# A change to a kernel

A Trainium2 kernel in raw Bass for eight cores. Each change is traced through the code before it is run; then its result is given, and at the end why.

## The inputs

From the reference program:

~~~python
kernel_name = 'mk_seq_postln_d1_jaxref_2048_d12554'
def setup_inputs(seed: int = 0):
    np.random.seed(seed)
    _w = jnp.asarray
    def _L0_attn_setup():
        import jax, jax.numpy as jnp
        import numpy as np
        B, S, H = (4, 2048, 2048)
        key = jax.random.key(seed)
        k1, k2, k3 = jax.random.split(key, 3)
        xav_qkv = float(np.sqrt(6.0 / (H + 3 * H)))
        xav_out = float(np.sqrt(6.0 / (H + H)))
        return {'hidden_states': jax.random.normal(k1, (B, S, H), dtype=jnp.float32), 'w_qkv': jax.random.uniform(k2, (3 * H, H), minval=-xav_qkv, maxval=xav_qkv, dtype=jnp.float32), 'b_qkv': jnp.zeros((3 * H,), dtype=jnp.float32), 'w_out': jax.random.uniform(k3, (H, H), minval=-xav_out, maxval=xav_out, dtype=jnp.float32), 'b_out': jnp.zeros((H,), dtype=jnp.float32)}
    _L0_attn_in = _L0_attn_setup()
    def _L0_ffn_setup():
        import jax, jax.numpy as jnp
        import numpy as np
        BLOCK = 64
        def dequant4bit(q, scale):
            return (q.astype(jnp.float32) - 7.5) * jnp.repeat(scale, BLOCK, axis=1)
        key = jax.random.key(seed)
        ks = jax.random.split(key, 11)
        B, S, D, H, R = (4, 2048, 2048, 8192, 16)
        return {'x1': jax.random.normal(ks[0], (B, S, D), jnp.float32), 'w_up_q': jax.random.randint(ks[1], (H, D), 0, 16, dtype=jnp.int32), 'w_up_scale': jax.random.uniform(ks[2], (H, D // BLOCK), jnp.float32) * 0.02, 'b_up': jax.random.normal(ks[3], (H,), jnp.float32) * 0.01, 'w_up_lora_a': jax.random.normal(ks[4], (D, R), jnp.float32) * 0.02, 'w_up_lora_b': jax.random.normal(ks[5], (R, H), jnp.float32) * 0.02, 'w_down_q': jax.random.randint(ks[6], (D, H), 0, 16, dtype=jnp.int32), 'w_down_scale': jax.random.uniform(ks[7], (D, H // BLOCK), jnp.float32) * 0.02, 'b_down': jax.random.normal(ks[8], (D,), jnp.float32) * 0.01, 'w_down_lora_a': jax.random.normal(ks[9], (H, R), jnp.float32) * 0.02, 'w_down_lora_b': jax.random.normal(ks[10], (R, D), jnp.float32) * 0.02}
    _L0_ffn_in = _L0_ffn_setup()
    _d = {
        "L0_attn_hidden_states": _L0_attn_in["hidden_states"],
        "L0_attn_w_qkv": _L0_attn_in["w_qkv"],
        "L0_attn_b_qkv": _L0_attn_in["b_qkv"],
        "L0_attn_w_out": _L0_attn_in["w_out"],
        "L0_attn_b_out": _L0_attn_in["b_out"],
        "L0_ffn_w_up_q": _L0_ffn_in["w_up_q"],
        "L0_ffn_w_up_scale": _L0_ffn_in["w_up_scale"],
        "L0_ffn_b_up": _L0_ffn_in["b_up"],
        "L0_ffn_w_up_lora_a": _L0_ffn_in["w_up_lora_a"],
        "L0_ffn_w_up_lora_b": _L0_ffn_in["w_up_lora_b"],
        "L0_ffn_w_down_q": _L0_ffn_in["w_down_q"],
        "L0_ffn_w_down_scale": _L0_ffn_in["w_down_scale"],
        "L0_ffn_b_down": _L0_ffn_in["b_down"],
        "L0_ffn_w_down_lora_a": _L0_ffn_in["w_down_lora_a"],
        "L0_ffn_w_down_lora_b": _L0_ffn_in["w_down_lora_b"],
    }
    _x0 = _d["L0_attn_hidden_states"]
    _d["L0_attn_hidden_states"] = jax.random.normal(jax.random.fold_in(jax.random.key(seed), 1), (4, 2048, 2048), dtype=_x0.dtype)
    del _x0
    return _d
~~~

## The kernel

This version passes the check below. Parts that the changes do not touch are left out, as marked.

~~~python
import contextlib
import numpy as np
import concourse.bass as bass
import concourse.mybir as mybir
from concourse.bass_utils import run_bass_kernel_spmd
F32 = mybir.dt.float32
BF16 = mybir.dt.bfloat16
I8 = mybir.dt.int8
AF = mybir.ActivationFunctionType
ALU = mybir.AluOpType
AX = mybir.AxisListType
EPS = 1e-5
D = 2048
T = 2048
TO = 1024
FF = 8192
R = 16
DC = D // 128
NCH = 40
RING = 7
C1 = 5
N1 = 14
PARTS = ((0, C1), (C1, DC))
NU = 64
NUNIT = 4 * NU
NW = 4
NQ = 3
NL = 16
LAST = NUNIT - NL
def unit_at(p):
    base = LAST - 3 * NL
    if p < base:
        return p
    g, r = divmod(p - base, 4)
    return base + 3 * g + r if r < 3 else LAST + g
PLACE = {unit_at(p): p for p in range(NUNIT)}
def build_program():
    nc = bass.Bass("TRN2", target_bir_lowering=False)
    RSQH = float(1.0 / np.sqrt(D))
    def din(name, shape, dtype=F32):
        return nc.dram_tensor(name, shape, dtype, kind="ExternalInput")
    xq = din("xq", [DC, 128, TO])
    xo = din("xo", [DC, 128, TO])
    xn = din("xn", [8, 128, 4096])
    xres = din("xres", [TO, D])
    wq0 = din("wq0", [DC, 128, 512])
    wq1 = din("wq1", [6, 128, 4096])
    wk = din("wk", [8, 128, 4096])
# ... lines 49 to 55 left out
    tsum = din("tsum", [128, 128])
    upq = din("upq", [NU, 128, 2048], I8)
    ups = din("ups", [32, 128, 256])
    bup = din("bup", [128, NU])
    aup = din("aup", [128, DC * R])
    bupl = din("bupl", [4, R, 2048])
    dnq = din("dnq", [NU, 128, 2048], I8)
    dns = din("dns", [128, D])
    adn = din("adn", [128, NU * R])
    bdnl = din("bdnl", [R, D])
    bdn = din("bdn", [D])
    y = nc.dram_tensor("y", [TO, D], F32, kind="ExternalOutput")
    LIMIT = 212800
    ARENA = nc.bump_sbuf(LIMIT)[0]
    SIZE = {F32: 4, BF16: 2, I8: 1}
    top = [0]
    def sb(name, n, dtype, at=None):
        start = top[0] if at is None else at
        end = start + (n * SIZE[dtype] + 31) // 32 * 32
        if at is None:
            top[0] = end
        assert end <= LIMIT, f"{name} overflows sbuf ({end})"
        return nc.alloc_sbuf_tensor_at(name, [128, n], dtype, offset=ARENA + start)
    s_bq, s_bv = sb("s_bq", DC, F32), sb("s_bv", DC, F32)
    s_bk = sb("s_bk", DC, BF16)
    s_bup = sb("s_bup", NU, F32)
    s_id = sb("s_id", 128, BF16)
    s_aup = sb("s_aup", DC * R, BF16)
    s_adn = sb("s_adn", NU * R, BF16)
    s_bupl = sb("s_bupl", 2048, BF16)
    s_bdnl = sb("s_bdnl", D, BF16)
    s_sm = sb("s_sm", 128, BF16)
    s_tp = sb("s_tp", 512, BF16)
    s_t = sb("s_t", 512, BF16)
    s_eps = sb("s_eps", 1, F32)
    s_r = sb("s_r", 8, F32)
    s_m4 = sb("s_m4", 32, F32)
    s_m = sb("s_m", 8, F32)
    s_mr = sb("s_mr", 8, F32)
    s_nb = sb("s_nb", 8, F32)
    s_sum = sb("s_sum", 8, F32)
    s_rs = sb("s_rs", 8, F32)
    s_bn = sb("s_bn", 8 * 4 * 6, F32)
    s_mv = sb("s_mv", 32, F32)
    s_std = sb("s_std", 16, F32)
    s_rstd = sb("s_rstd", 16, F32)
    s_nmr = sb("s_nmr", 16, F32)
    top[0] = (top[0] + 63) // 64 * 64
    KB = 1024
    R1 = top[0]
    R2, R3, R4 = R1 + 32 * KB, R1 + 64 * KB, R1 + 96 * KB
    CH = R1 + 128 * KB
    PW = CH + RING * 8 * KB
    s_xq = sb("s_xq", DC * TO, BF16, R1)
    s_xo = sb("s_xo", DC * TO, BF16, R2)
    s_qt = sb("s_qt", DC * TO, BF16, R3)
    s_qk = sb("s_qk", DC * TO, BF16, R4)
    s_qa = [sb("s_qa", 8 * TO, F32, R4), sb("s_qa1", (N1 - 8) * TO, F32, R2)]
    s_pt = sb("s_pt", DC * TO, BF16, R3)
    s_px = sb("s_px", DC * TO, BF16, R4)
    s_ctx = sb("s_ctx", DC * TO, BF16, R1)
    s_ch = [sb(f"s_ch{i}", 4096, BF16, CH + i * 8 * KB) for i in range(RING)]
    s_p = [sb(f"s_p{i}", T, BF16, PW + i * 4 * KB) for i in range(2)]
    s_h = [sb(f"s_h{i}", D, F32, R2 + i * 8 * KB) for i in range(8)]
    s_bo = sb("s_bo", D, F32, PW)
    s_bdn = sb("s_bdn", D, F32, PW)
# ... lines 122 to 131 left out
    def cols(b, n):
        return b[:, :].rearrange("p (c o) -> p c o", o=n)
# ... lines 134 to 138 left out
    wd_v = [cols(b, 512) for b in s_w]
    ld_v = [cols(b, 512) for b in s_l]
    qu_v = [cols(b, 128) for b in s_q]
    qd_v = [cols(b, 512) for b in s_q]
# ... lines 143 to 145 left out
    def qa(G, qb):
        return s_qa[G // 8][:, G % 8 * TO + qb * 512:G % 8 * TO + qb * 512 + 512]
    def x2(u):
        return (s_x2a if u < 32 else s_x2b)[:, (u % 32) * 512:(u % 32) * 512 + 512]
    with contextlib.ExitStack() as stack:
        en = stack.enter_context
        ps = en(nc.psum_tensor("ps", [128, 4096], F32))
        def bank(b):
            return ps[:, b * 512:(b + 1) * 512]
        def bank16(b):
            return ps[:, b * 512:(b + 1) * 512].bitcast(BF16).rearrange("p (c t) -> p c t", t=128)
        def S(name):
            return en(nc.semaphore(name))
        def SS(name, n):
            return [S(f"{name}{i}") for i in range(n)]
# ... lines 161 to 167 left out
        d_ya, d_yb = S("d_ya"), S("d_yb")
# ... lines 169 to 172 left out
        pe_l1, pe_l2, pe_u, pe_w, pe_d = S("pe_l1"), S("pe_l2"), S("pe_u"), S("pe_w"), S("pe_d")
# ... lines 174 to 178 left out
        dv_rs, dv_n, dv_tr, dv_h, dv_bn, dv_mv, dv_rstd = (S(n) for n in ("dv_rs", "dv_n", "dv_tr", "dv_h", "dv_bn", "dv_mv", "dv_rstd"))
        dv_x, dv_tb, dv_q, dv_d, dv_nmr, dv_y = (S(n) for n in ("dv_x", "dv_tb", "dv_q", "dv_d", "dv_nmr", "dv_y"))
        po_b, po_d = S("po_b"), S("po_d")
        def pair(g):
            if g < 16:
                return g % 4
            return (g - 16) % 3 if g < 32 else (1, 0, 3, 2)[g % 4]
        def key_blocks(qt):
            return (0, 1, 2, 3) if qt == 1 else (2, 3, 0, 1)
        def up_bank(hf, u):
            return (4 * ((u // 4) % 2) + u % 4 + 4 * hf) % 8
        def dn_bank(hf, db, t):
            return (4 * ((db + 1) % 2) + t + 4 * hf) % 8
        def prog_pool(g):
            def chunk(k):
                if k >= RING:
                    if k - RING < 32:
                        g.wait_ge(pe_t1, max(4, 2 * (k - RING) + 2))
                    else:
                        g.wait_ge(pe_o, 8 * ((k - RING - 32) // 2 + 1))
                src = wq1[k - 2] if k < 8 else (wk, xn, wv, wo)[k // 8 - 1][k % 8]
                g.dma_start(s_ch[k % RING][:, :], src).then_inc(d_ch[k % RING], 16)
            for part, (c0, c1) in enumerate(PARTS):
# ... lines 202 to 204 left out
                for k in range(2, N1 // 2):
                    g.dma_start(s_ch[k][:, 256 * c0:256 * c1], wq1[k - 2][:, 256 * c0:256 * c1]).then_inc(d_ch[k] if part else d_wa[k - 2], 16)
            g.dma_start(s_id[:, :], ident[:, :]).then_inc(d_cc, 16)
            g.dma_start(s_bk[:, :], bk[:, :]).then_inc(d_cc, 16)
# ... lines 209 to 211 left out
            for j in range(4):
                g.dma_start(s_bupl[32 * j:32 * j + R, :], bupl[j]).then_inc(d_z, 16)
                g.dma_start(s_bdnl[32 * j:32 * j + R, :], bdnl[:, :]).then_inc(d_z, 16)
            for k in range(7, 10):
                chunk(k)
# ... lines 217 to 224 left out
            for t in range(8):
# ... lines 226 to 229 left out
                g.wait_ge(d_bo, 16)
                g.tensor_tensor(s_h[t][:, :], s_h[t][:, :], s_bo[:, :], ALU.add).then_inc(po_b, 1)
            for k in range(34, NCH):
                chunk(k)
            g.wait_ge(d_bd, 16)
            for t in range(8):
                g.wait_ge(ac_h, t + 1)
                g.tensor_tensor(s_h[t][:, :], s_h[t][:, :], s_bdn[:, :], ALU.add).then_inc(po_d, 1)
        def prog_sync(s):
            s.dma_start(s_bq[:, :], bq[:, :]).then_inc(d_c, 16)
# ... lines 240 to 242 left out
            for t in range(4):
                s.dma_start(s_h[t][:, :], xres[t * 128:(t + 1) * 128, :]).then_inc(d_xr[t], 16)
            s.wait_ge(pe_tr, 16)
            s.dma_start(s_bo[:, :], bo[:].partition_broadcast(128)).then_inc(d_bo, 16)
            s.wait_ge(pe_t0, 48)
            s.wait_ge(pe_t1, 48)
            for t in range(4, 8):
                s.dma_start(s_h[t][:, :], xres[t * 128:(t + 1) * 128, :]).then_inc(d_xr[t], 16)
            s.wait_ge(po_b, 8)
            s.dma_start(s_bdn[:, :], bdn[:].partition_broadcast(128)).then_inc(d_bd, 16)
            s.wait_ge(pe_o, 16)
            for p in range(NUNIT):
                n = unit_at(p)
                hf, i = n // 128, n % 128
                if i < NU and i % 2 == 0:
                    k = hf * 32 + i // 2
                    if k >= 2:
                        s.wait_ge(dv_q, (k - 2) // 32 * 128 + (k - 2) % 32 * 2 + 2)
                    s.dma_start(s_su[k % 2][:, :], ups[i // 2]).then_inc(d_su[k % 2], 16)
                if p >= NQ:
                    s.wait_ge(dv_q, p - NQ + 1)
                s.dma_start(s_q[p % NQ][:, :], upq[i] if i < NU else dnq[i - NU]).then_inc(d_q[p % NQ], 16)
                if 20 <= p < 28 and p % 2 == 0:
                    a = (p - 20) // 2
                    s.wait_ge(dv_tb, 4)
                    for g in range(4):
                        s.dma_start(xt_v[32 * g:32 * g + 32, :, 512 + a * 128:512 + a * 128 + 128],
                                    tb_r[32 * a:32 * a + 32, :, g, :]).then_inc(d_xt, 16)
                if p == 48:
                    s.wait_ge(po_d, 8)
                    s.dma_start(s_sd[:, :], dns[:, :]).then_inc(d_sd, 16)
            for t in range(4, 8):
                s.wait_ge(dv_y, t - 3)
                s.dma_start(y[t * 128:(t + 1) * 128, 0:1024], s_h[t][:, 0:1024]).then_inc(d_yb, 16)
            s.wait_ge(d_ya, 16 * 4)
            s.wait_ge(d_yb, 16 * 8)
        def prog_pe(t):
            def chunk_ready(k):
                t.wait_ge(d_ch[k % RING], 16 * ((k - 2) // RING + 1 if k % RING < 2 else k // RING + 1))
            def mm(b, w, x, first, last):
                return t.matmul(bank(b), w, x, start=first, stop=last)
            for part, (c0, c1) in enumerate(PARTS):
                done0, done1 = (pe_t0, pe_t1) if part else (pe_a0, pe_a1)
                for c in range(c0, c1):
                    t.wait_ge(d_x0[c], 16)
                    t.wait_ge(d_w0[c], 16)
                    for o in range(4):
                        if part and c == c0:
                            t.wait_ge(ev_a0, N1 - (N1 - 1 - o) % 4)
                            t.wait_ge(ev_a1, N1 - (N1 - 1 - o) % 4)
                        for qb in range(2):
                            m = mm(2 * o + qb, ch512[c // 8][:, c % 8, o * 128:(o + 1) * 128],
                                   xq_v[:, c, qb * 512:qb * 512 + 512], c == c0, c == c1 - 1)
                            if c == c1 - 1:
                                m.then_inc(done1 if qb else done0, 1)
                for G in range(4, N1):
                    k = G // 2
                    if part:
                        chunk_ready(k)
                        t.wait_ge(ev_t0, G - 3)
                        t.wait_ge(ev_t1, G - 3)
                    else:
                        t.wait_ge(d_wa[k - 2], 16)
                        t.wait_ge(ev_a0, G - 3)
                        t.wait_ge(ev_a1, G - 3)
                    for c in range(c0, c1):
                        for qb in range(2):
                            m = mm(2 * pair(G) + qb, ch256[k][:, c, (G % 2) * 128:(G % 2) * 128 + 128],
                                   xq_v[:, c, qb * 512:qb * 512 + 512], c == c0, c == c1 - 1)
                            if c == c1 - 1:
                                m.then_inc(done1 if qb else done0, 1)
            def tile(G, k, half, source, ready=None):
                b = 2 * pair(G)
                chunk_ready(k)
# ... lines 317 to 319 left out
                for c in range(DC):
                    if ready is not None:
                        t.wait_ge(ev_t0, ready + c + 1)
                        t.wait_ge(ev_t1, ready + c + 1)
                    for qb in range(2):
                        m = mm(b + qb, ch256[k % RING][:, c, half * 128:half * 128 + 128],
                               source[:, c, qb * 512:qb * 512 + 512], c == 0, c == DC - 1)
                        if c == DC - 1:
# ... lines 328 to 330 left out
            for G in range(16, 32):
                tile(G, G // 2, G % 2, qt_v, 0 if G == 16 else None)
                if G == 20:
                    t.wait_ge(d_cc, 16 * 5)
# ... lines 335 to 341 left out
            def transposes(qt):
                t.wait_ge(dv_n, qt + 1)
                for hb in range(2):
                    for i in range(8):
                        kc = 8 * hb + i
                        m = t.transpose(bank16(4 * (qt % 2) + hb)[:, i, :], s_p[qt % 2][:, kc * 128:(kc + 1) * 128], s_id[:, :])
                    m.then_inc(pe_tr, 1)
            t.wait_ge(d_xo, 16 * DC)
            for qt in range(8):
# ... lines 351 to 357 left out
                for i, kb in enumerate(key_blocks(qt)):
# ... lines 359 to 361 left out
                    for c in range(DC):
                        if qt == 0 and i == 0 and c == DC - 1:
                            t.wait_ge(ev_t0, 32)
                            t.wait_ge(ev_t1, 32)
                        m = mm(4 * (qt % 2) + kb, qk_v[:, c, qt * 128:(qt + 1) * 128],
                               (xq_v if kb < 2 else xo_v)[:, c, (kb % 2) * 512:(kb % 2) * 512 + 512], c == 0, c == DC - 1)
                    m.then_inc(pe_s, 1)
                if qt:
                    transposes(qt - 1)
            def px(G, qb):
                k = G // 2
                chunk_ready(k)
                t.wait_ge(ac_tr, 4 * qb + 4)
                t.wait_ge(dv_tr, 4 * qb + 4)
                for c in range(DC):
                    m = mm(2 * pair(G) + qb, ch256[k % RING][:, c, (G % 2) * 128:(G % 2) * 128 + 128],
                           pt_v[:, c, qb * 512:qb * 512 + 512], c == 0, c == DC - 1)
                m.then_inc(pe_t1 if qb else pe_t0, 1)
# ... lines 380 to 391 left out
            for G in range(48, 64):
                tile(G, G // 2, G % 2, px_v, 32 if G == 48 else None)
            def norm_transposes(i):
                t.wait_ge(ac_xb, i + 1)
                if i >= 2:
                    t.wait_ge(ac_x, i - 1)
                    t.wait_ge(dv_x, i - 1)
                for hb in range(2):
                    for j in range(8):
                        c = 8 * hb + j
                        m = t.transpose(bank16(4 + 2 * (i % 2) + hb)[:, j, :], s_xb[i % 2][:, c * 128:(c + 1) * 128], s_id[:, :])
                    m.then_inc(pe_x, 1)
            for sl in range(4):
                for i in range(8):
                    h = 8 * sl + i
                    if h < 2:
                        t.wait_ge(ev_t1 if h else ev_t0, 62)
                    elif h == 4:
                        t.wait_ge(ev_t1, 64)
                    if h >= 4:
                        t.wait_ge(dv_h, h - 3)
                    for c in range(DC):
                        if i == 0 and c % 8 == 0:
                            chunk_ready(32 + 2 * sl + c // 8)
                        if h == 0:
                            t.wait_ge(ev_t0, 48 + c + 1)
                        m = mm(h % 4, ctx_v[:, c, i * 128:(i + 1) * 128], ch512[(32 + 2 * sl + c // 8) % RING][:, c % 8, :],
                               c == 0, c == DC - 1)
                    m.then_inc(pe_o, 1)
                    if sl == 3 and 2 <= i < 6:
                        norm_transposes(i - 2)
            def low_rank_down(hf, db, i):
                mm(dn_bank(hf, db, i), s_t[32 * i:32 * i + R, i * 128:(i + 1) * 128],
                   s_bdnl[32 * i:32 * i + R, db * 512:(db + 1) * 512], False, True).then_inc(pe_d, 1)
            t.wait_ge(d_z, 16 * 8)
            for hf in range(2):
                h0 = hf * 512
                if hf:
                    t.wait_ge(d_xt, 16 * 16)
                else:
                    t.wait_ge(ac_x, 4)
                    t.wait_ge(dv_x, 4)
                t.wait_ge(dv_h, 32)
                if hf:
                    t.wait_ge(dv_d, 12)
                b1, b2 = (3 + 4 * hf) % 8, 4 * hf
                for c in range(DC):
                    j = c % 4
                    m = t.matmul(bank(b1)[32 * j:32 * j + R, :], aup_v[:, c, :], xt_v[:, c, h0:h0 + 512], start=(c < 4), stop=(c >= DC - 4))
                m.then_inc(pe_l1, 1)
                for u in range(NU):
                    n = hf * 128 + u
                    t.wait_ge(dv_q, n + 1)
                    if u == 3:
                        t.wait_ge(ac_l1, 5 * (hf + 1))
                    if u >= 8 and u % 8 < 4:
                        t.wait_ge(ac_u, hf * NU + u - 7)
                    ahead = u % 8 >= 4
                    for c in range(DC):
                        m = mm(up_bank(hf, u), wu_v[n % NW][:, c, :], xt_v[:, c, h0:h0 + 512], c == 0 and not ahead, c == DC - 1 and ahead)
                    m.then_inc(pe_w, 1)
                    if u == 1:
                        t.wait_ge(ac_l1, 5 * hf + 4)
                        mm(b1, s_sm[:, :], s_tp[:, :], True, True).then_inc(pe_l1, 1)
                    if u % 8 == 3:
                        for j in range(4):
                            t.matmul(bank(up_bank(hf, u - 3 + j)), s_bupl[32 * j:32 * j + R, (u // 4) * 128:(u // 4) * 128 + 128],
                                     s_t[32 * j:32 * j + R, :], start=False, stop=True).then_inc(pe_u, 1)
                        if u > 3:
                            t.wait_ge(ac_u, hf * NU + u - 3)
                        elif hf:
                            t.wait_ge(dv_d, 16)
                        for j in range(4):
                            t.matmul(bank(up_bank(hf, u + 1 + j)), s_bupl[32 * j:32 * j + R, (u // 4 + 1) * 128:(u // 4 + 1) * 128 + 128],
                                     s_t[32 * j:32 * j + R, :], start=True, stop=False)
                for i in range(16):
                    t.wait_ge(ac_u, hf * NU + max(57, 4 * i + 4))
                    for j in range(4):
                        m = t.matmul(bank(b2)[32 * j:32 * j + R, :], adn_v[:, 4 * i + j, :], x2(4 * i + j), start=(i == 0), stop=(i == 15))
                m.then_inc(pe_l2, 1)
                for db in range(4 if hf == 0 else 3):
                    if db == 1:
                        t.wait_ge(ac_l2, 5 * (hf + 1))
                    elif db >= 2:
                        t.wait_ge(dv_d, hf * 16 + 4 * (db - 1))
                    for ug in range(16):
                        n = hf * 128 + 64 + db * 16 + ug
                        t.wait_ge(dv_q, PLACE[n] + 1)
                        for u4 in range(4):
                            u = 4 * ug + u4
                            for i in range(4):
                                m = mm(dn_bank(hf, db, i), x2(u)[:, i * 128:(i + 1) * 128], wd_v[n % NW][:, u4, :], u == 0, False)
                        m.then_inc(pe_w, 1)
                        if db == 0 and ug == 1:
                            t.wait_ge(ac_l2, 5 * hf + 4)
                            mm(b2, s_sm[:, :], s_tp[:, :], True, True).then_inc(pe_l2, 1)
                    if db == 0:
                        t.wait_ge(ac_l2, 5 * (hf + 1))
                    for i in range(4):
                        low_rank_down(hf, db, i)
            t.wait_ge(dv_d, 24)
            for i in range(4):
                for u in range(NU):
                    if i == 0 and u % 4 == 0:
                        t.wait_ge(dv_q, PLACE[LAST + u // 4] + 1)
                    mm(dn_bank(1, 3, i), x2(u)[:, i * 128:(i + 1) * 128], ld_v[u // 4][:, u % 4, :], u == 0, False)
                low_rank_down(1, 3, i)
        def prog_act(a):
            def std(i):
                a.wait_ge(dv_mv, i + 1)
                a.activation(s_std[:, i:i + 1], s_mv[:, 2 * i + 1:2 * i + 2], AF.Sqrt, bias=s_eps[:, 0:1]).then_inc(ac_std, 1)
            def normed(i):
                a.wait_ge(dv_nmr, i + 1)
                if i >= 6:
                    a.wait_ge(dv_tb, i - 5)
                elif i >= 2:
                    a.wait_ge(pe_x, 2 * (i - 1))
                a.activation(s_xb[i % 2][:, :], s_h[i][:, :], AF.Identity, scale=s_rstd[:, i:i + 1],
                             bias=s_nmr[:, i:i + 1]).then_inc(ac_xb, 1)
            def norm_transposed(i):
                a.wait_ge(pe_x, 2 * i + 1)
                a.activation(xt_v[:, 0:8, i * 128:(i + 1) * 128], bank16(4 + 2 * (i % 2)), AF.Copy).then_inc(ac_x, 1)
            def residual(i):
                a.activation(s_h[i][:, :], s_h[i][:, :], AF.Identity, scale=s_rstd[:, i:i + 1],
                             bias=s_nmr[:, i:i + 1]).then_inc(ac_h, 1)
            def store(i, c0, done):
                a.wait_ge(dv_nmr, 9 + i)
                a.activation(s_h[i][:, c0:D], s_h[i][:, c0:D], AF.Identity, scale=s_rstd[:, 8 + i:9 + i],
                             bias=s_nmr[:, 8 + i:9 + i]).then_inc(ac_y, 1)
                a.wait_ge(ac_y, i + 1)
                a.dma_start(y[i * 128:(i + 1) * 128, c0:D], s_h[i][:, c0:D]).then_inc(done, 16)
            a.wait_ge(d_c, 16 * 3)
            a.wait_ge(dv_i, 2)
            for G in range(N1):
                a.wait_ge(pe_a0, G + 1)
                a.activation(qa(G, 0), bank(2 * pair(G)), AF.Identity, bias=s_bq[:, G:G + 1]).then_inc(ev_a0, 1)
            a.wait_ge(ev_t0, N1)
            for G in range(N1, 32):
                a.wait_ge(pe_t0, G + 1)
                if G < 16:
                    a.activation(qt_v[:, G, 0:512], bank(2 * pair(G)), AF.Identity, bias=s_bq[:, G:G + 1]).then_inc(ev_t0, 1)
                else:
                    a.activation(qk_v[:, G - 16, 0:512], bank(2 * pair(G)), AF.Copy).then_inc(ev_t0, 1)
            def transposed(qt):
                a.wait_ge(pe_tr, 2 * qt + 1)
                a.activation(pt_v[:, 0:8, qt * 128:(qt + 1) * 128], bank16(4 * (qt % 2)), AF.Copy).then_inc(ac_tr, 1)
# ... lines 538 to 548 left out
            for G in range(32, 34):
                a.wait_ge(pe_t0, G + 1)
                a.activation(px_v[:, G - 32, 0:512], bank(2 * pair(G)), AF.Copy).then_inc(ev_t0, 1)
            transposed(7)
            for G in range(34, 64):
                a.wait_ge(pe_t0, G + 1)
                if G < 48:
                    a.activation(px_v[:, G - 32, 0:512], bank(2 * pair(G)), AF.Copy).then_inc(ev_t0, 1)
                else:
                    a.activation(ctx_v[:, G - 48, 0:512], bank(2 * pair(G)), AF.Identity, bias=s_bv[:, G - 48:G - 47]).then_inc(ev_t0, 1)
            for i in range(8):
                std(i)
                if i < 4:
                    normed(i)
                if 2 <= i < 6:
                    norm_transposed(i - 2)
            for hf in range(2):
                b1, b2 = (3 + 4 * hf) % 8, 4 * hf
                a.wait_ge(pe_l1, 2 * hf + 1)
                for j in range(4):
                    a.activation(s_tp[32 * j:32 * j + R, :], bank(b1)[32 * j:32 * j + R, :], AF.Copy).then_inc(ac_l1, 1)
                if hf == 0:
                    normed(4)
                    normed(5)
                a.wait_ge(pe_l1, 2 * hf + 2)
                a.activation(s_t[:, :], bank(b1), AF.Copy).then_inc(ac_l1, 1)
                for u in range(NU):
                    if u % 8 < 4:
                        a.wait_ge(pe_u, hf * 32 + u // 8 * 4 + u % 4 + 1)
                    else:
                        a.wait_ge(pe_w, hf * 128 + u + 1)
                    if hf:
                        a.activation(x2(u).rearrange("p (t a s) -> p a t s", t=4, a=4), bank(up_bank(hf, u)).rearrange("p (a t s) -> p a t s", t=4, a=4),
                                     AF.Relu, bias=s_bup[:, u:u + 1]).then_inc(ac_u, 1)
                    else:
                        if u == 32:
                            a.wait_ge(d_xt, 16 * 16)
                        a.activation(x2(u), bank(up_bank(hf, u)), AF.Relu, bias=s_bup[:, u:u + 1]).then_inc(ac_u, 1)
                    if hf == 0 and u == 3:
                        normed(6)
                        normed(7)
                    if hf == 0 and u % 4 == 3 and 3 < u < 36:
                        residual(u // 4 - 1)
                    if hf and u == 5:
                        for i in range(4):
                            std(8 + i)
                    if hf and u == 11:
                        for i in range(4):
                            store(i, 0, d_ya)
                a.wait_ge(pe_l2, 2 * hf + 1)
                for j in range(4):
                    a.activation(s_tp[32 * j:32 * j + R, :], bank(b2)[32 * j:32 * j + R, :], AF.Copy).then_inc(ac_l2, 1)
                a.wait_ge(pe_l2, 2 * hf + 2)
                a.activation(s_t[:, :], bank(b2), AF.Copy).then_inc(ac_l2, 1)
            for i in range(4, 8):
                std(8 + i)
                store(i, 1024, d_yb)
        def prog_dve(v):
            def transposed(qt):
                v.wait_ge(pe_tr, 2 * qt + 2)
                v.tensor_copy(pt_v[:, 8:16, qt * 128:(qt + 1) * 128], bank16(4 * (qt % 2) + 1)).then_inc(dv_tr, 1)
            def dequantise(p):
                n = unit_at(p)
                hf, i = n // 128, n % 128
                v.wait_ge(d_q[p % NQ], 16 * (p // NQ + 1))
                if n >= LAST:
                    v.wait_ge(pe_w, 128 + NU)
                    if n >= LAST + 8:
                        v.wait_ge(d_ya, 16 * 4)
                elif n >= NW:
                    v.wait_ge(pe_w, n - NW + 1)
                if i < NU:
                    k = hf * 32 + i // 2
                    v.wait_ge(d_su[k % 2], 16 * (k // 2 + 1))
                    v.scalar_tensor_tensor(wu_v[n % NW], qu_v[p % NQ], 7.5,
                                           s_su[k % 2][:, (i % 2) * 128:(i % 2) * 128 + 128].unsqueeze(1).to_broadcast([128, DC, 128]),
                                           ALU.subtract, ALU.mult).then_inc(dv_q, 1)
                else:
                    db = (i - NU) // 16
                    v.wait_ge(d_sd, 16)
                    v.scalar_tensor_tensor(ld_v[n - LAST] if n >= LAST else wd_v[n % NW], qd_v[p % NQ], 7.5,
                                           s_sd[:, db * 512:(db + 1) * 512].unsqueeze(1).to_broadcast([128, 4, 512]),
                                           ALU.subtract, ALU.mult).then_inc(dv_q, 1)
            def stats(k, i, blk):
                v.bn_stats(s_bn[:, (i * 4 + blk) * 6:(i * 4 + blk) * 6 + 6], s_h[i][:, blk * 512:(blk + 1) * 512]).then_inc(dv_bn, 1)
            def moments(k, i):
                v.bn_aggr(s_mv[:, 2 * k:2 * k + 2], s_bn[:, i * 24:(i + 1) * 24]).then_inc(dv_mv, 1)
            def rstd(k):
                v.wait_ge(ac_std, k + 1)
                v.reciprocal(s_rstd[:, k:k + 1], s_std[:, k:k + 1]).then_inc(dv_rstd, 1)
            def offset(k):
                v.wait_ge(dv_rstd, k + 1)
                v.tensor_scalar(s_nmr[:, k:k + 1], s_mv[:, 2 * k:2 * k + 1], s_rstd[:, k:k + 1], -1.0,
                                ALU.mult, ALU.mult).then_inc(dv_nmr, 1)
            def norm_transposed(i):
                v.wait_ge(pe_x, 2 * i + 2)
                v.tensor_copy(xt_v[:, 8:16, i * 128:(i + 1) * 128], bank16(5 + 2 * (i % 2))).then_inc(dv_x, 1)
            def block_transposed(t):
                v.wait_ge(ac_xb, 5 + t)
                v.transpose(tb_w[:, :, t, :], s_xb[t % 2][:, :].rearrange("p (b s) -> p b s", s=32)).then_inc(dv_tb, 1)
            def second(i, c1):
                rstd(8 + i)
                offset(8 + i)
                if c1:
                    v.tensor_scalar(s_h[i][:, 0:c1], s_h[i][:, 0:c1], s_mv[:, 16 + 2 * i:17 + 2 * i], s_rstd[:, 8 + i:9 + i],
                                    ALU.subtract, ALU.mult).then_inc(dv_y, 1)
            v.memset(s_eps[:, :], EPS).then_inc(dv_i, 1)
            v.memset(s_tp[:, :], 0.0).then_inc(dv_i, 1)
            v.wait_ge(d_c, 16 * 3)
            for G in range(N1):
                v.wait_ge(pe_a1, G + 1)
                v.tensor_scalar(qa(G, 1), bank(2 * pair(G) + 1), s_bq[:, G:G + 1], None, ALU.add).then_inc(ev_a1, 1)
            for G in range(N1):
                v.wait_ge(pe_t0, G + 1)
                v.wait_ge(ev_a0, G + 1)
                v.tensor_tensor(qt_v[:, G, 0:512], bank(2 * pair(G)), qa(G, 0), ALU.add).then_inc(ev_t0, 1)
                v.wait_ge(pe_t1, G + 1)
                v.wait_ge(ev_a1, G + 1)
                v.tensor_tensor(qt_v[:, G, 512:1024], bank(2 * pair(G) + 1), qa(G, 1), ALU.add).then_inc(ev_t1, 1)
            for G in range(N1, 32):
                v.wait_ge(pe_t1, G + 1)
                if G < 16:
                    v.tensor_scalar(qt_v[:, G, 512:1024], bank(2 * pair(G) + 1), s_bq[:, G:G + 1], None, ALU.add).then_inc(ev_t1, 1)
                else:
                    v.tensor_copy(qk_v[:, G - 16, 512:1024], bank(2 * pair(G) + 1)).then_inc(ev_t1, 1)
            v.wait_ge(pe_r, 1)
            v.tensor_copy(s_r[:, :], ps[:, 7 * 512:7 * 512 + 8]).then_inc(dv_r, 1)
            for qt in range(8):
                b = 4 * (qt % 2)
                for i, kb in enumerate(key_blocks(qt)):
                    v.wait_ge(pe_s, 4 * qt + i + 1)
                    v.reduce_max(s_m4[:, 4 * qt + i:4 * qt + i + 1], bank(b + kb), AX.X).then_inc(dv_m4, 1)
                v.wait_ge(dv_m4, 4 * qt + 4)
                v.reduce_max(s_m[:, qt:qt + 1], s_m4[:, 4 * qt:4 * qt + 4], AX.X).then_inc(dv_m, 1)
                v.wait_ge(dv_r, 1)
                v.wait_ge(dv_m, qt + 1)
                v.tensor_tensor(s_mr[:, qt:qt + 1], s_m[:, qt:qt + 1], s_r[:, qt:qt + 1], ALU.add).then_inc(dv_mr, 1)
                v.wait_ge(dv_mr, qt + 1)
                v.tensor_scalar(s_nb[:, qt:qt + 1], s_r[:, qt:qt + 1], s_mr[:, qt:qt + 1], RSQH,
                                ALU.subtract, ALU.mult).then_inc(dv_nb, 1)
                if qt:
                    transposed(qt - 1)
                v.wait_ge(ac_exp, qt + 1)
                v.reciprocal(s_rs[:, qt:qt + 1], s_sum[:, qt:qt + 1]).then_inc(dv_rs, 1)
                v.wait_ge(dv_rs, qt + 1)
                v.tensor_scalar(s_p[qt % 2][:, :], s_p[qt % 2][:, :], s_rs[:, qt:qt + 1], None, ALU.mult).then_inc(dv_n, 1)
            transposed(7)
            for G in range(32, 64):
                v.wait_ge(pe_t1, G + 1)
                if G < 48:
                    v.tensor_copy(px_v[:, G - 32, 512:1024], bank(2 * pair(G) + 1)).then_inc(ev_t1, 1)
                else:
                    v.tensor_scalar(ctx_v[:, G - 48, 512:1024], bank(2 * pair(G) + 1), s_bv[:, G - 48:G - 47], None,
                                    ALU.add).then_inc(ev_t1, 1)
            for sl in range(4):
                for i in range(8):
                    h = 8 * sl + i
                    v.wait_ge(pe_o, h + 1)
                    if sl == 0:
                        v.wait_ge(po_b, i + 1)
                    hb = s_h[i][:, sl * 512:(sl + 1) * 512]
                    v.tensor_tensor(hb, bank(h % 4), hb, ALU.add).then_inc(dv_h, 1)
                    v.wait_ge(dv_h, h + 1)
                    stats(h, i, sl)
                    if sl == 2 and i % 2:
                        dequantise(i // 2)
                    if sl == 3:
                        v.wait_ge(dv_bn, h + 1)
                        moments(i, i)
                        rstd(i)
                        offset(i)
                        if 2 <= i < 6:
                            norm_transposed(i - 2)
            def block_end(hf, db, j):
                i, k = 4 * hf + j, hf * 16 + db * 4 + j
                v.wait_ge(pe_d, k + 1)
                v.wait_ge(po_d, i + 1)
                hb = s_h[i][:, db * 512:(db + 1) * 512]
                v.tensor_tensor(hb, bank(dn_bank(hf, db, j)), hb, ALU.add).then_inc(dv_d, 1)
                v.wait_ge(dv_d, k + 1)
                stats(32 + k, i, db)
                if db == 3:
                    v.wait_ge(dv_bn, 32 + k + 1)
                    moments(8 + i, i)
            for p in range(NW, NUNIT):
                dequantise(p)
                if p in (NW + 3, NW + 4, NW + 8, NW + 9):
                    block_transposed((NW + 3, NW + 4, NW + 8, NW + 9).index(p))
                n = unit_at(p) - 3
                hf, i = n // 128, n % 128
                if n < LAST - 3 and i >= NU and i % 16 == 15:
                    for j in range(4):
                        block_end(hf, (i - NU) // 16, j)
                if p == 128 + 10:
                    for j in range(4):
                        second(j, 0)
            for j in range(4):
                block_end(1, 2, j)
            for j in range(4):
                block_end(1, 3, j)
                second(4 + j, 1024)
        with nc.Block() as blk:
            blk.gpsimd(prog_pool)
            blk.sync(prog_sync)
            blk.tensor(prog_pe)
            blk.vector(prog_dve)
            blk.scalar(prog_act)
    return nc
def column_order():
    return np.arange(D).reshape(128, DC).T.reshape(-1)
def lay_out_shared(w_qkv, b_qkv, w_out, b_out, w_up_q, w_up_scale, b_up, a_up, b_upl, w_dn_q, w_dn_scale, b_dn, a_dn, b_dnl):
    f32 = np.float32
    j = column_order()
    def arr(a):
        return np.asarray(a, dtype=f32)
    def flat(a, *shape):
        return np.ascontiguousarray(a).reshape(shape)
    def chunks(w):
        return flat(w.reshape(16, 128, 8, 256).transpose(2, 1, 0, 3), 8, 128, 4096)
    w_qkv, b_qkv = arr(w_qkv), arr(b_qkv)
    wqT = w_qkv[:D].T
    return {
# ... lines 771 to 780 left out
        "tsum": np.tile(np.pad(np.eye(R, dtype=f32), (0, 32 - R)), (4, 4)),
# ... lines 782 to 792 left out
def lay_out_tokens(x, half):
    own, other = x[half * TO:(half + 1) * TO], x[(1 - half) * TO:(2 - half) * TO]
    def transposed(a):
        return np.ascontiguousarray(a.T).reshape(16, 128, TO)
    both = np.concatenate([own, other], axis=0)
    return {
        "xq": transposed(own),
        "xo": transposed(other),
        "xn": np.ascontiguousarray(both.reshape(16, 128, 8, 256).transpose(2, 1, 0, 3)).reshape(8, 128, 4096),
        "xres": np.ascontiguousarray(own[:, column_order()]),
    }
# ... lines 804 to 818 left out
    for core in range(8):
# ... lines 820 to 823 left out
~~~

## The check

Each version is built for the chip and then run in the instruction-level simulator with its race detector on. The run must end, and the outputs must be finite and agree with the reference within bounds. A version can fail by a data race, a semaphore race, a deadlock, NaN or inf, wrong values, a read of memory that it has not written, or a refusal by the build. The simulator fills memory that was never written with NaN and refuses most reads of bytes that still belong to an earlier tile. The race detector takes semaphore waits and drains, with what follows from them, as order. Queue order serves between TensorE's matmuls and transposes, except in the row-tile case below; on another engine it does not order a compute instruction's write after an earlier compute instruction's read, whatever the distance. It also counts as data races, when nothing orders them, two engines on one PSUM bank and 32-partition quadrant, reads included; two matmuls from different row tiles of one tiling mode into one bank and quadrant; and two Pool instructions in which different Q7 cores both read or both write the same 16 partitions, the cores being counted from each operand's start partition. A wait on an engine's compute instruction covers its earlier compute instructions. Most reads of SBUF or PSUM bytes last written under another tensor's name are refused, padding included.

## Change 1, to the kernel above

~~~diff
--- before.py
+++ after.py
@@ -27,6 +27,7 @@
 NQ = 3
 NL = 16
 LAST = NUNIT - NL
+CUTS = (0, 640, 1280, D)
 def unit_at(p):
     base = LAST - 3 * NL
     if p < base:
@@ -95,7 +96,7 @@
     s_nb = sb("s_nb", 8, F32)
     s_sum = sb("s_sum", 8, F32)
     s_rs = sb("s_rs", 8, F32)
-    s_bn = sb("s_bn", 8 * 4 * 6, F32)
+    s_bn = sb("s_bn", 8 * 8 * 6, F32)
     s_mv = sb("s_mv", 32, F32)
     s_std = sb("s_std", 16, F32)
     s_rstd = sb("s_rstd", 16, F32)
@@ -271,11 +272,14 @@
                 if p == 48:
                     s.wait_ge(po_d, 8)
                     s.dma_start(s_sd[:, :], dns[:, :]).then_inc(d_sd, 16)
-            for t in range(4, 8):
+            for t in range(4, 7):
                 s.wait_ge(dv_y, t - 3)
                 s.dma_start(y[t * 128:(t + 1) * 128, 0:1024], s_h[t][:, 0:1024]).then_inc(d_yb, 16)
+            for k in range(2):
+                s.wait_ge(dv_y, 4 + k)
+                s.dma_start(y[7 * 128:8 * 128, CUTS[k]:CUTS[k + 1]], s_h[7][:, CUTS[k]:CUTS[k + 1]]).then_inc(d_yb, 16)
             s.wait_ge(d_ya, 16 * 4)
-            s.wait_ge(d_yb, 16 * 8)
+            s.wait_ge(d_yb, 16 * 9)
         def prog_pe(t):
             def chunk_ready(k):
                 t.wait_ge(d_ch[k % RING], 16 * ((k - 2) // RING + 1 if k % RING < 2 else k // RING + 1))
@@ -420,9 +424,9 @@
                     m.then_inc(pe_o, 1)
                     if sl == 3 and 2 <= i < 6:
                         norm_transposes(i - 2)
-            def low_rank_down(hf, db, i):
-                mm(dn_bank(hf, db, i), s_t[32 * i:32 * i + R, i * 128:(i + 1) * 128],
-                   s_bdnl[32 * i:32 * i + R, db * 512:(db + 1) * 512], False, True).then_inc(pe_d, 1)
+            def low_rank_down(hf, db, i, j0=0, j1=512, b=None):
+                t.matmul(bank(dn_bank(hf, db, i) if b is None else b)[:, j0:j1], s_t[32 * i:32 * i + R, i * 128:(i + 1) * 128],
+                         s_bdnl[32 * i:32 * i + R, db * 512 + j0:db * 512 + j1], start=False, stop=True).then_inc(pe_d, 1)
             t.wait_ge(d_z, 16 * 8)
             for hf in range(2):
                 h0 = hf * 512
@@ -491,11 +495,17 @@
                         low_rank_down(hf, db, i)
             t.wait_ge(dv_d, 24)
             for i in range(4):
-                for u in range(NU):
-                    if i == 0 and u % 4 == 0:
-                        t.wait_ge(dv_q, PLACE[LAST + u // 4] + 1)
-                    mm(dn_bank(1, 3, i), x2(u)[:, i * 128:(i + 1) * 128], ld_v[u // 4][:, u % 4, :], u == 0, False)
-                low_rank_down(1, 3, i)
+                for j0, j1 in ((0, 512),) if i < 3 else ((0, 256), (256, 512)):
+                    b = dn_bank(1, 3, i)
+                    if j0:
+                        b = 0
+                        t.wait_ge(dv_d, 28)
+                    for u in range(NU):
+                        if i == 0 and u % 4 == 0:
+                            t.wait_ge(dv_q, PLACE[LAST + u // 4] + 1)
+                        t.matmul(bank(b)[:, j0:j1], x2(u)[:, i * 128:(i + 1) * 128], ld_v[u // 4][:, u % 4, j0:j1],
+                                 start=(u == 0), stop=False)
+                    low_rank_down(1, 3, i, j0, j1, b)
         def prog_act(a):
             def std(i):
                 a.wait_ge(dv_mv, i + 1)
@@ -602,7 +612,7 @@
                 a.activation(s_t[:, :], bank(b2), AF.Copy).then_inc(ac_l2, 1)
             for i in range(4, 8):
                 std(8 + i)
-                store(i, 1024, d_yb)
+                store(i, 1024 if i < 7 else CUTS[2], d_yb)
         def prog_dve(v):
             def transposed(qt):
                 v.wait_ge(pe_tr, 2 * qt + 2)
@@ -629,10 +639,13 @@
                     v.scalar_tensor_tensor(ld_v[n - LAST] if n >= LAST else wd_v[n % NW], qd_v[p % NQ], 7.5,
                                            s_sd[:, db * 512:(db + 1) * 512].unsqueeze(1).to_broadcast([128, 4, 512]),
                                            ALU.subtract, ALU.mult).then_inc(dv_q, 1)
-            def stats(k, i, blk):
-                v.bn_stats(s_bn[:, (i * 4 + blk) * 6:(i * 4 + blk) * 6 + 6], s_h[i][:, blk * 512:(blk + 1) * 512]).then_inc(dv_bn, 1)
-            def moments(k, i):
-                v.bn_aggr(s_mv[:, 2 * k:2 * k + 2], s_bn[:, i * 24:(i + 1) * 24]).then_inc(dv_mv, 1)
+            taken = [0]
+            def stats(i, blk, n=512):
+                v.bn_stats(s_bn[:, (i * 8 + blk) * 6:(i * 8 + blk) * 6 + 6], s_h[i][:, blk * n:(blk + 1) * n]).then_inc(dv_bn, 1)
+                taken[0] += 1
+            def moments(k, i, groups=4):
+                v.wait_ge(dv_bn, taken[0])
+                v.bn_aggr(s_mv[:, 2 * k:2 * k + 2], s_bn[:, i * 48:i * 48 + 6 * groups]).then_inc(dv_mv, 1)
             def rstd(k):
                 v.wait_ge(ac_std, k + 1)
                 v.reciprocal(s_rstd[:, k:k + 1], s_std[:, k:k + 1]).then_inc(dv_rstd, 1)
@@ -646,11 +659,11 @@
             def block_transposed(t):
                 v.wait_ge(ac_xb, 5 + t)
                 v.transpose(tb_w[:, :, t, :], s_xb[t % 2][:, :].rearrange("p (b s) -> p b s", s=32)).then_inc(dv_tb, 1)
-            def second(i, c1):
+            def second(i, cuts):
                 rstd(8 + i)
                 offset(8 + i)
-                if c1:
-                    v.tensor_scalar(s_h[i][:, 0:c1], s_h[i][:, 0:c1], s_mv[:, 16 + 2 * i:17 + 2 * i], s_rstd[:, 8 + i:9 + i],
+                for c0, c1 in zip(cuts, cuts[1:]):
+                    v.tensor_scalar(s_h[i][:, c0:c1], s_h[i][:, c0:c1], s_mv[:, 16 + 2 * i:17 + 2 * i], s_rstd[:, 8 + i:9 + i],
                                     ALU.subtract, ALU.mult).then_inc(dv_y, 1)
             v.memset(s_eps[:, :], EPS).then_inc(dv_i, 1)
             v.memset(s_tp[:, :], 0.0).then_inc(dv_i, 1)
@@ -709,11 +722,10 @@
                     hb = s_h[i][:, sl * 512:(sl + 1) * 512]
                     v.tensor_tensor(hb, bank(h % 4), hb, ALU.add).then_inc(dv_h, 1)
                     v.wait_ge(dv_h, h + 1)
-                    stats(h, i, sl)
+                    stats(i, sl)
                     if sl == 2 and i % 2:
                         dequantise(i // 2)
                     if sl == 3:
-                        v.wait_ge(dv_bn, h + 1)
                         moments(i, i)
                         rstd(i)
                         offset(i)
@@ -723,13 +735,24 @@
                 i, k = 4 * hf + j, hf * 16 + db * 4 + j
                 v.wait_ge(pe_d, k + 1)
                 v.wait_ge(po_d, i + 1)
-                hb = s_h[i][:, db * 512:(db + 1) * 512]
-                v.tensor_tensor(hb, bank(dn_bank(hf, db, j)), hb, ALU.add).then_inc(dv_d, 1)
-                v.wait_ge(dv_d, k + 1)
-                stats(32 + k, i, db)
+                if k == 31:
+                    for part in range(2):
+                        v.wait_ge(pe_d, k + 1 + part)
+                        hb = s_h[i][:, db * 512 + part * 256:db * 512 + part * 256 + 256]
+                        v.tensor_tensor(hb, bank(0 if part else dn_bank(hf, db, j))[:, part * 256:part * 256 + 256], hb, ALU.add).then_inc(dv_d, 1)
+                        v.wait_ge(dv_d, k + 1 + part)
+                        stats(i, 2 * db + part, 256)
+                else:
+                    hb = s_h[i][:, db * 512:(db + 1) * 512]
+                    v.tensor_tensor(hb, bank(dn_bank(hf, db, j)), hb, ALU.add).then_inc(dv_d, 1)
+                    v.wait_ge(dv_d, k + 1)
+                    if i == 7:
+                        stats(i, 2 * db, 256)
+                        stats(i, 2 * db + 1, 256)
+                    else:
+                        stats(i, db)
                 if db == 3:
-                    v.wait_ge(dv_bn, 32 + k + 1)
-                    moments(8 + i, i)
+                    moments(8 + i, i, 8 if i == 7 else 4)
             for p in range(NW, NUNIT):
                 dequantise(p)
                 if p in (NW + 3, NW + 4, NW + 8, NW + 9):
@@ -741,12 +764,12 @@
                         block_end(hf, (i - NU) // 16, j)
                 if p == 128 + 10:
                     for j in range(4):
-                        second(j, 0)
+                        second(j, ())
             for j in range(4):
                 block_end(1, 2, j)
             for j in range(4):
                 block_end(1, 3, j)
-                second(4 + j, 1024)
+                second(4 + j, (0, 1024) if j < 3 else CUTS[:3])
         with nc.Block() as blk:
             blk.gpsimd(prog_pool)
             blk.sync(prog_sync)
~~~

### Trace

1. The hunks in order.
- `CUTS = (0, 640, 1280, D)` is a new module constant.
- `s_bn` grows from 192 to 384 fp32 columns.
- `prog_sync`: rows of tile 7 leave in two column pieces; the last wait becomes `d_yb` 16*9.
- `low_rank_down` gains a column range and a bank; the defaults are 0, 512 and `dn_bank`.
- Last down block, i = 3: split into columns 0:256 in `dn_bank(1,3,3)` and 256:512 in bank 0, with a wait on `dv_d` 28.
- `prog_act`: `store(7, ...)` starts at column 1280.
- `stats` and `moments`: slot stride 8 per tile, a counter `taken`, and the `dv_bn` wait moved into `moments`.
- `second` takes a tuple of cuts.
- First pass: `stats(i, sl)`, and the explicit `dv_bn` wait is gone.
- `block_end`: two halves for k = 31, and 256-wide statistics for tile 7.
- The callers of `second` are changed.

2. Space, since the limit is near. The small tensors up to `s_rs`, with each size padded to 32 bytes: 64+64+32+256+256+512+2048+4096+4096+256+1024+1024 = 13728; `s_eps` and `s_r` bring 13792; `s_m4` 13920; `s_m`, `s_mr`, `s_nb`, `s_sum`, `s_rs` 14080. `s_bn` is now 1536, giving 15616. `s_mv` 15744, then three of 64: 15936, already a multiple of 64. R1 = 15936, CH = 147008, PW = 147008 + 57344 = 204352. `s_p[1]`, `s_bo` and `s_bdn` all end at 212544, below 212800. The overlay tensors on lines 122 to 131 are left out, and no end above PW + 8 KB is printed. The sum closes with 256 bytes free.

3. Banks of the split. `dn_bank(1,3,i)` = (4*(4%2) + i + 4)%8 = 4+i, so i = 3 gives bank 7. `dn_bank(1,2,t)` = (4+t+4)%8 = t, so bank 0 last held block k = 24. Can the new matmul with `start=(u == 0)` hit bank 0 before the DVE has read it? `t.wait_ge(dv_d, 28)` comes first. `block_end(1,2,0..3)` have k = 24..27 and raise `dv_d` to 25..28, each from the tensor_tensor that reads the bank. All four reads are complete. Bank 7 was last read at k = 23, covered by `t.wait_ge(dv_d, 24)`.

4. Accumulation bits. The Trainium skill's PSUM page says that a first matmul clears the bits of the whole 2 KiB bank over the quadrants written. Would the second half's start wipe the first half? The halves lie in different banks, 7 and 0, and no other group is open in bank 0, since k = 24 was closed by its low-rank matmul. In bank 0, u = 0 starts, u = 1..63 add, and `low_rank_down(1, 3, 3, 256, 512, 0)` adds with `start=False` to the same columns 256:512. Its rhs is `s_bdnl[96:112, 1792:2048]`, width 256, matching the output; the lhsT is `s_t[96:112, 384:512]`. The full-row moving operand `ld_v[u // 4][:, u % 4, 256:512]` is also 256 wide.

5. Row tiles in one bank. `low_rank_down(1,2,0)` wrote bank 0 from rows 0..31 and the new one writes it from rows 96..127. Is there an order beyond the queue? The first increments `pe_d` to 25, the DVE waits for that before k = 24, and PE waits for `dv_d` 28. That chain is semaphores throughout. The 128-row matmuls between them are another tiling mode.

6. Engine collisions. While PE fills bank 0, the DVE may read banks 4 to 7. For k = 31, part 0 waits `pe_d` 32 and reads bank 7 columns 0:256; part 1 waits `pe_d` 33 and reads bank 0 columns 256:512. Count of `pe_d`: 16 for hf 0, 12 for hf 1 blocks 0..2 giving 28, then 29, 30, 31 for i = 0..2, 32 and 33 for i = 3. The counts agree, and PE writes no bank after 33. ACT's last bank reads are the `pe_l2` copies, before the low-rank matmuls of db 0.

7. Can the new PE wait deadlock? The DVE reaches `block_end(1,2,j)` after p = 255. That last `dequantise` waits for `pe_w` 192 and `d_ya` 64, neither of which needs the split. `block_end(1,2,3)` needs `pe_d` 28, reached before i = 0 starts. Within i = 3 the DVE needs only earlier PE work to get to 28. No cycle arises.

8. `dv_d` for k = 31 goes to 32 and then 33, with waits `k + 1 + part` = 32 and 33 placed right after each increment. The largest `dv_d` wait elsewhere is 28. Each half's `stats` follows the wait on its own write.

9. Counter `taken`. First pass, h = 24: 25 stats so far, so the wait is 25, equal to the removed `h + 1`; h = 31 gives 32. hf 0 adds 16: for k = 12 the wait is 45 = 32+12+1, as before. hf 1 adds 5 per block for db 0..2 (tile 7 twice), so 63; db 3 gives 64, 65, 66 and then 68 for tile 7. The stats are emitted in that order on one engine, so each wait is met by the instructions just before it.

10. Slots. Tile i uses columns 48i onward. Tile 7 in the second pass writes slots 56..63, columns 336..383, within 384. db 0 writes blocks 0 and 1, db 1 writes 2 and 3, db 2 writes 4 and 5, k = 31 writes `2 * db + part` = 6 and 7. The data columns are blk*256, covering 0..2047. `moments(15, 7, 8)` reads 336:384, all written; other tiles read 24 columns, all written. Is the rewrite of slots 56..59 ordered after the first-pass aggregate read? Queue order alone would not serve on the DVE. The aggregate increments `dv_mv`, ACT's `std(7)` waits for it, and `rstd(7)` waits `ac_std` 8, so it is ordered. Equal group counts give the same mean and variance.

11. Output of tile 7. `second(7, (0,640,1280))` issues two tensor_scalars, `dv_y` 4 and 5; tiles 4..6 raise 1, 2, 3 through `(0, 1024)`. `second(j, ())` issues none. Sync waits 1, 2, 3 and then `4 + k` = 4, 5, and stores 0:640 and 640:1280. ACT writes and stores 1280:2048. The ranges are disjoint and complete, and on SBUF each engine stays within its own columns.

12. Are these in-place writes ordered after the statistics' reads of `s_h[7]`? For the DVE the path is `dv_bn` 68, bn_aggr, `dv_mv`, ACT Sqrt, `ac_std` 16, `rstd`. For ACT it is `dv_nmr` 16, which covers earlier DVE work. The scalars `s_mv` and `s_rstd` are ready through `dv_rstd` in `offset`.

13. `d_yb`: 3 + 2 from sync and 4 from ACT is 9 DMAs, 144 = 16*9. Only the total is waited for, so no partial count is ambiguous. Operands: the 256-wide fp32 PSUM reads are one PSUM input per DVE instruction, which the Trainium skill's PSUM page allows.

14. Weighing. No fault was found in counts, banks, orders or space. The riskiest new access is the restart of bank 0, closed by `t.wait_ge(dv_d, 28)`; second is the DVE read of its half, closed by `v.wait_ge(pe_d, k + 1 + part)`. The left-out overlay lines leave a small doubt about space. The forecast is a pass.

Verdict before the run: it passes the check (chance of passing: 93 in 100).

### Result

The version passed the check. It also gave the right result on a Trainium2 chip.

## Why change 1 passed

A near version failed with a data race:

~~~text
PsumBankConflict: PSUM bank conflict (core 0): DVE READ(ps) and the earlier PE WRITE(ps) both use PSUM bank 7, partitions 0-31, and nothing orders them: the earlier instruction is PE instruction #7833 and engine DVE is only synchronized with PE instructions through #7812.
Prior Instruction I-9638 :  PE Matmult out=[dt.float32@ps_set+3840:[[4096, 128], [1, 256]]] in=[dt.bfloat16@s_l5_112_set+256:[[2048, 128], [1, 256]], dt.bfloat16@s_x2a_101_set+10624:[[16384, 128], [1, 128]]] start_tensor_calc=False stop_tensor_calc=False tile_size=(128, 128) tile_position=(0, 0) 
[cut]
~~~

From that version to this one (the hunks that bear on the fault; 2 others are left out):

~~~diff
--- before.py
+++ after.py
@@ -425,6 +425,6 @@
                     if sl == 3 and 2 <= i < 6:
                         norm_transposes(i - 2)
-            def low_rank_down(hf, db, i, j0=0, j1=512):
-                t.matmul(bank(dn_bank(hf, db, i))[:, j0:j1], s_t[32 * i:32 * i + R, i * 128:(i + 1) * 128],
+            def low_rank_down(hf, db, i, j0=0, j1=512, b=None):
+                t.matmul(bank(dn_bank(hf, db, i) if b is None else b)[:, j0:j1], s_t[32 * i:32 * i + R, i * 128:(i + 1) * 128],
                          s_bdnl[32 * i:32 * i + R, db * 512 + j0:db * 512 + j1], start=False, stop=True).then_inc(pe_d, 1)
             t.wait_ge(d_z, 16 * 8)
@@ -497,10 +497,14 @@
             for i in range(4):
                 for j0, j1 in ((0, 512),) if i < 3 else ((0, 256), (256, 512)):
+                    b = dn_bank(1, 3, i)
+                    if j0:
+                        b = 0
+                        t.wait_ge(dv_d, 28)
                     for u in range(NU):
                         if i == 0 and u % 4 == 0:
                             t.wait_ge(dv_q, PLACE[LAST + u // 4] + 1)
-                        t.matmul(bank(dn_bank(1, 3, i))[:, j0:j1], x2(u)[:, i * 128:(i + 1) * 128], ld_v[u // 4][:, u % 4, j0:j1],
+                        t.matmul(bank(b)[:, j0:j1], x2(u)[:, i * 128:(i + 1) * 128], ld_v[u // 4][:, u % 4, j0:j1],
                                  start=(u == 0), stop=False)
-                    low_rank_down(1, 3, i, j0, j1)
+                    low_rank_down(1, 3, i, j0, j1, b)
         def prog_act(a):
             def std(i):
@@ -739,5 +740,5 @@
                         v.wait_ge(pe_d, k + 1 + part)
                         hb = s_h[i][:, db * 512 + part * 256:db * 512 + part * 256 + 256]
-                        v.tensor_tensor(hb, bank(dn_bank(hf, db, j))[:, part * 256:part * 256 + 256], hb, ALU.add).then_inc(dv_d, 1)
+                        v.tensor_tensor(hb, bank(0 if part else dn_bank(hf, db, j))[:, part * 256:part * 256 + 256], hb, ALU.add).then_inc(dv_d, 1)
                         v.wait_ge(dv_d, k + 1 + part)
                         stats(i, 2 * db + part, 256)
~~~

The easiest place to break is the last down-projection block, now computed in two column halves so that the DVE can read the first half while PE still computes the second. `dn_bank(1, 3, 3)` is bank 7. If both halves stayed there, `block_end` for k = 31, part 0, would pass `v.wait_ge(pe_d, k + 1 + part)` at 32 and read bank 7 while PE's 64 matmuls for columns 256:512 wrote the same bank.

The near version did that: its matmul line used `bank(dn_bank(1, 3, i))[:, j0:j1]` for both halves. Its message names bank 7, and the PE write at `ps_set+3840`, which is 7*512 + 256, the second half. Disjoint columns do not help. The Trainium skill's PSUM page makes bank and 32-partition quadrant the unit of collision, and the detector uses the same unit.

Here `b = 0` moves the second half to another bank, and `bank(0 if part else dn_bank(hf, db, j))` reads it there. Bank 0 held block k = 24. `t.wait_ge(dv_d, 28)` keeps the new start behind the DVE's reads for k = 24 to 27, and part 1 waits for `pe_d` 33, after PE's last matmul.

The trace in hindsight. The forecast was right. Steps 3 and 6 decided it: they place the halves in banks 7 and 0, close the reuse of bank 0 with `dv_d` 28, and close the DVE's reads with `pe_d` 32 and 33. Recounted: `pe_d` 16 + 12 + 3 + 2 = 33, `taken` 32 + 16 + 15 + 5 = 68, `d_yb` 3 + 2 + 4 = 9. Step 8 is false in "The largest `dv_d` wait elsewhere is 28": the other branch of `block_end` has `v.wait_ge(dv_d, k + 1)`, which asks for 29, 30 and 31 at k = 28 to 30; each follows its own increment, so the forecast does not change. Step 2 rested on left-out overlay lines; the pass settles that doubt, as the build accepted the layout.

To carry over. When a PSUM result is split by columns so that one engine reads the first part while TensorE writes the rest, check that the parts lie in different banks, and that the borrowed bank's earlier reader is waited for before the new start.
